# A change to a kernel

A Trainium2 kernel in Tile for eight cores. Each change is traced through the code before it is run; then its result is given, and at the end why.

## The inputs

From the reference program:

~~~python
kernel_name = 'mk_adaln_d1_jaxref_r4_cf851a'
_drawn_inputs = setup_float32
def setup_float32(seed: int=0):
    np.random.seed(seed)
    _w = jnp.asarray
    def _L0_attn_setup():
        import jax, jax.numpy as jnp
        import numpy as np
        B, SQ, H = (2, 512, 512)
        NH = 16
        HN = H // NH
        key = jax.random.key(0)
        ks = jax.random.split(key, 6)
        query = jax.random.normal(ks[0], (B, SQ, H), dtype=jnp.float32)
        k_in = jax.random.normal(ks[1], (B, SQ, H), dtype=jnp.float32)
        v_in = jax.random.normal(ks[2], (B, SQ, H), dtype=jnp.float32)
        Wqkv = jax.random.normal(ks[3], (3 * H, H), dtype=jnp.float32) * (1.0 / np.sqrt(H))
        Wproj = jax.random.normal(ks[4], (H, H), dtype=jnp.float32) * (1.0 / np.sqrt(H))
        bproj = jnp.zeros((H,), dtype=jnp.float32)
        return {'query': query, 'key': k_in, 'value': v_in, 'Wqkv': Wqkv, 'Wproj': Wproj, 'bproj': bproj}
    _L0_attn_in = _L0_attn_setup()
    def _L0_ffn_setup():
        import jax, jax.numpy as jnp
        import numpy as np
        B, S, D, H = (4, 512, 512, 2048)
        def fwht(x):
            orig_shape = x.shape
            n = orig_shape[-1]
            x = x.reshape(-1, n)
            h = 1
            while h < n:
                xb = x.reshape(-1, n // (2 * h), 2, h)
                a = xb[:, :, 0, :]
                b = xb[:, :, 1, :]
                x = jnp.stack([a + b, a - b], axis=2).reshape(-1, n)
                h *= 2
            scale = jnp.asarray(1.0 / np.sqrt(n), dtype=x.dtype)
            return (x * scale).reshape(orig_shape)
        key = jax.random.key(0)
        kx, k1, k2, k3 = jax.random.split(key, 4)
        x = jax.random.normal(kx, (B, S, D), dtype=jnp.float32)
        W1 = jax.random.normal(k1, (H, D), dtype=jnp.float32) * (1.0 / np.sqrt(D))
        W2 = jax.random.normal(k2, (D, H), dtype=jnp.float32) * (1.0 / np.sqrt(H))
        W3 = jax.random.normal(k3, (H, D), dtype=jnp.float32) * (1.0 / np.sqrt(D))
        return {'x': x, 'W1': W1, 'W2': W2, 'W3': W3}
    _L0_ffn_in = _L0_ffn_setup()
    _L0_c = _w((lambda *s: np.random.randn(*s).astype(np.float32) * 0.05)(2, 512))
    _L0_wmod = _w((lambda *s: np.random.randn(*s).astype(np.float32) * 0.05)(512, 6 * 512) * 512 ** (-0.5))
    _d = {'L0_attn_query': _L0_attn_in['query'], 'L0_attn_key': _L0_attn_in['key'], 'L0_attn_value': _L0_attn_in['value'], 'L0_attn_Wqkv': _L0_attn_in['Wqkv'], 'L0_attn_Wproj': _L0_attn_in['Wproj'], 'L0_attn_bproj': _L0_attn_in['bproj'], 'L0_ffn_W1': _L0_ffn_in['W1'], 'L0_ffn_W2': _L0_ffn_in['W2'], 'L0_ffn_W3': _L0_ffn_in['W3'], 'L0_c': _L0_c, 'L0_wmod': _L0_wmod}
    _x0 = _d['L0_attn_query']
    _d['L0_attn_query'] = jax.random.normal(jax.random.fold_in(jax.random.key(0), 1), (2, 2048, 512), dtype=_x0.dtype)
    del _x0
    return _d
def setup_float32(seed=0):
    import zlib
    import numpy as np
    out = dict(_drawn_inputs(seed))
    spreads = {'L0_attn_bproj': (0.0, 1.191)}
    factors = {'L0_attn_Wqkv': 3.951, 'L0_attn_Wproj': 3.93}
    for name, (base, spread) in spreads.items():
        noise = np.random.default_rng([zlib.crc32(name.encode()), seed]).standard_normal(out[name].shape)
        drawn = base * np.exp(spread * noise) if base else spread * noise
        out[name] = jnp.asarray(drawn.astype(out[name].dtype))
    for name, factor in factors.items():
        out[name] = (out[name] * factor).astype(out[name].dtype)
    return out
def setup_inputs():
    return {k: jnp.asarray(v).astype(jnp.bfloat16) for k, v in setup_float32(0).items()}
~~~

## The kernel

This version passes the check below. Parts that the changes do not touch are left out, as marked.

~~~python
import contextlib
import numpy as np
import ml_dtypes
import concourse.bass as bass
import concourse.tile as tile
from concourse import mybir
BF = mybir.dt.bfloat16
F32 = mybir.dt.float32
AF = mybir.ActivationFunctionType
ALU = mybir.AluOpType
ET = mybir.EngineType
GROUPS = [list(range(8))]
NORM = 1.0 / float(np.sqrt(32.0))
SHIFT = 62.0
EPS = 1e-5
PIECES = [(0, 64), (512, 64), (1024, 64), (1536, 64)]
PIECE_OF = [0, 0, 1, 1, 2, 2, 3, 3]
LAST_QC = (1, 3, 5, 7)
def input_shard_spec():
    eight = ("core_a", "core_b", "hbm")
    return {
        "L0_ffn_W1": (eight, None),
        "L0_ffn_W3": (eight, None),
        "L0_ffn_W2": (eight, None),
        "L0_attn_Wproj": (eight, None),
    }
def _hadamard(n):
    h = np.ones((1, 1), np.float32)
    while h.shape[0] < n:
        h = np.block([[h, h], [h, -h]])
    return h
def kernel(tc, ins, outs):
# ... lines 33 to 45 left out
    with contextlib.ExitStack() as st:
        const = st.enter_context(tc.sbuf_pool(name="const", bufs=1))
        work = st.enter_context(tc.sbuf_pool(name="work", bufs=2))
        ppool = st.enter_context(tc.sbuf_pool(name="ppool", bufs=2))
        psum = st.enter_context(tc.psum_pool(name="psum", bufs=1))
        pv = {}
        spool = [None, None]
        rot = [["MA", "MB"], 0]
        held = [None]
        def open_phase(name, banks):
            if spool[0] is not None:
                spool[1].close()
            spool[1] = contextlib.ExitStack()
            spool[0] = spool[1].enter_context(tc.psum_pool(name=name, bufs=1))
            rot[0] = banks
            rot[1] = 0
        slow = {}
        last = [None]
        now = [0]
        pending = {}
        def mtile(shape, dtype, name):
            banks = rot[0]
            order = [banks[(rot[1] + i) % len(banks)] for i in range(len(banks))]
            order = [t for t in order if t != held[0]]
            tag = next((t for t in order if slow.get(t, 0) <= now[0]), order[0])
            rot[1] = banks.index(tag) + 1
            last[0] = tag
            slow.pop(tag, None)
            if tag in pending:
                pending.pop(tag)()
            return (psum if tag in ("MA", "MB") else spool[0]).tile(shape, dtype, name=name, tag=tag)
        def hold():
            held[0] = last[0]
        def release():
            held[0] = None
        st.callback(lambda: spool[1].close())
        open_phase("psA", ["MA", "MC"])
        xb = [const.tile([128, 8, 512], BF, name=f"xb{i}", tag="og", bufs=2) for i in range(2)]
        wm = [const.tile([128, 4, 512], BF, name=f"wm{i}", tag="fw", bufs=2) for i in range(2)]
        wmr = const.tile([128, 4, 256], BF, name="wmr")
        call = const.tile([12, 128], BF, name="call")
        ident = const.tile([128, 128], BF, name="ident")
        had = const.tile([128, 128], BF, name="had")
        bp = const.tile([1, 512], BF, name="bp")
        xr = const.tile([128, 4, 512], BF, name="xr")
        def load_x(eng, n0, n):
            eng.dma_start(
                out=xb[n0 // 8][:, n0 % 8 : n0 % 8 + n, :],
                in_=xf[bass.ds(b_own * 2048 + 128 * n0, 128 * n), :].rearrange("(n p) d -> p n d", p=128),
            )
# ... lines 96 to 104 left out
        WT = const.tile([128, 4, 4, 96], BF, name="WT")
# ... lines 106 to 111 left out
        mhalf = const.tile([128, 4], F32, name="mhalf")
        nc.vector.memset(mhalf[:], -0.5)
        Vaug = const.tile([128, 16, 4, 33], BF, name="Vaug")
        nc.vector.memset(Vaug[:, :, :, 32:33], 1.0)
        ones = const.tile([1, 128], BF, name="ones")
        nc.vector.memset(ones[:], 1.0)
        warm = const.tile([128, 512], BF, name="warm")
        nc.vector.memset(warm[:], 0.0)
        hT = const.tile([128, 4, 2048], BF, name="hT")
        mv = const.tile([128, 16, 2], F32, name="mv")
        KT = const.tile([128, 2048], BF, name="KT")
        QT = const.tile([128, 2048], BF, name="QT")
        WR = const.tile([128, 4, 3, 128], BF, name="WR")
        sT = const.tile([128, 12], BF, name="sT")
        msc = const.tile([128, 8], F32, name="msc")
        def pe_warm(n):
            wt = psum.tile([128, 512], F32, name="wt", tag="PV")
            for _ in range(n):
                nc.tensor.matmul(wt[:], warm[:, 0:128], warm[:], start=True, stop=True)
        xns = {}
        def ln_chunk(j):
            xc = xb[j // 2][:, 4 * (j % 2) : 4 * (j % 2) + 4, :]
            xn = work.tile([128, 4, 512], BF, name="xn")
            stt = work.tile([128, 4, 6], F32, name="stt")
            ve = work.tile([128, 4], F32, name="ve")
            rs = work.tile([128, 4], F32, name="rs")
# ... lines 138 to 152 left out
        def h_chunk(j, engs):
            xn = xns.pop(j)
            for c2 in range(2):
                T = mtile([128, 2, 512], BF, "T")
# ... lines 157 to 178 left out
        def mod_own():
            th = const.tile([12, 128], F32, name="th")
            nc.scalar.activation(out=th[:], in_=call[:], func=AF.Tanh, scale=0.5)
            sl = const.tile([12, 128], F32, name="sl")
            slb = const.tile([12, 128], BF, name="slb")
# ... lines 184 to 202 left out
        def reorder_w():
            for t, eng in ((1, nc.scalar), (0, nc.gpsimd), (2, nc.scalar)):
                o = WR[:, :, t, :].rearrange("p c (i d) -> p c i d", i=4)
                i = WT[:, :, :, 32 * t : 32 * t + 32]
                if eng is nc.scalar:
                    eng.copy(o, i)
                else:
                    eng.tensor_copy(o, i)
        W13s = const.tile([128, 2, 4, 256], BF, name="W13s")
        W2s = const.tile([128, 16, 64], BF, name="W2s")
        Wps = const.tile([128, 4, 64], BF, name="Wps")
        W13 = const.tile([128, 8, 2, 4, 256], BF, name="W13")
        W2g = const.tile([128, 8, 16, 64], BF, name="W2g")
        PM = const.tile([128, 8, 512], BF, name="PM")
        pms = const.tile([128, 512], BF, name="pms")
        ga = const.tile([128, 512], F32, name="ga")
        gb = const.tile([128, 512], F32, name="gb")
        cb1 = const.tile([128, 512], F32, name="cb1")
        sb = const.tile([128, 512], F32, name="sb")
        def broadcast(dst, src, pattern="R p f -> S p R f", stream=None):
            with tc.collective(replica_groups=GROUPS, shared_outs=[dst], sems=1, stream=stream) as cc:
                inc = cc.remote_dma_broadcast_einops(dst, src, remote_sem=cc.sems[0], repeat=pattern)
                cc.wait_inc(cc.sems[0], inc, acquire=[dst])
        def weights_load():
            nc.sync.dma_start_transpose(out=W2s[:], in_=ins["L0_ffn_W2"][:, :])
# ... lines 228 to 238 left out
        W2h = const.tile([128, 16, 64], BF, name="W2h")
        had16 = [None]
        def weights_gp():
            srep = const.tile([128, 4, 2, 64], BF, name="srep")
            cur = W2s
            for s in range(4):
                h = 1 << s
                nxt = const.tile([128, 16, 64], BF if s == 3 else F32, name=f"fw{s}", tag="fw", bufs=2)
# ... lines 247 to 259 left out
        def weights_w13():
            broadcast(
                W13[:].rearrange("p r a b c -> p r (a b c)"), W13s[:].rearrange("p a b c -> p (a b c)")
            )
        def weights_pe():
            srep, cur = had16[0]
            ps_r = mtile([128, 256], F32, "ps_r")
            for k in range(4):
                nc.tensor.matmul(ps_r[:], srep[:, k, :, :], wmr[:, k, :], start=(k == 0), stop=(k == 3))
            nc.vector.tensor_copy(pms[:, 256:512], ps_r[:])
            yield ("c", 1024)
            for hh in range(2):
                ps_h = mtile([128, 8, 64], F32, "ps_h")
                nc.tensor.matmul(ps_h[:], had[:], cur[:, 8 * hh : 8 * hh + 8, :], start=True, stop=True)
                nc.vector.tensor_copy(W2h[:, 8 * hh : 8 * hh + 8, :], ps_h[:])
                yield ("c", 512)
            broadcast(PM[:], pms[:])
            broadcast(W2g[:].rearrange("p r a b -> p r (a b)"), W2h[:].rearrange("p a b -> p (a b)"))
        def weights_post():
            mods = PM[:, :, 256:512].rearrange("p (m h) f -> p m h f", h=2)
            def guard(dst, m):
                sg = work.tile([128, 512], F32, name="sg", tag="tA")
                d = dst[:].rearrange("p (h f) -> p h f", h=2)
                s_ = sg[:].rearrange("p (h f) -> p h f", h=2)
                nc.vector.tensor_scalar(s_, mods[:, m], 0.0, 0.5, op0=ALU.is_ge, op1=ALU.subtract)
                nc.vector.scalar_tensor_tensor(d, mods[:, m], -1.0, mods[:, m], op0=ALU.mult, op1=ALU.max)
                nc.vector.scalar_tensor_tensor(d, d, 0.25, s_, op0=ALU.max, op1=ALU.mult)
            guard(ga, 0)
            guard(gb, 3)
            nc.gpsimd.tensor_copy(sb[:].rearrange("p (h f) -> p h f", h=2), mods[:, 1])
            nc.gpsimd.tensor_scalar(
                cb1[:].rearrange("p (h f) -> p h f", h=2), mods[:, 2], 1.0, None, op0=ALU.add
            )
        def proj_t(t, j, dst):
            for ch in range(4):
                nc.tensor.matmul(
                    dst, WR[:, ch, t, :], hT[:, ch, 512 * j : 512 * j + 512], start=(ch == 0), stop=(ch == 3)
                )
        def k_chunk(j, dst, eng=None):
            proj_t(1, j, dst)
            if eng == "a":
                nc.scalar.copy(KT[:, 512 * j : 512 * j + 512], dst)
            else:
                nc.vector.tensor_copy(KT[:, 512 * j : 512 * j + 512], dst)
        def q_chunk(j, dst, eng=None):
            proj_t(0, j, dst)
            nc.vector.tensor_copy(QT[:, 512 * j : 512 * j + 512], dst)
        def v_chunk(j, dst, eng=None):
            for t in range(4):
                n = 4 * j + t
                for ch in range(4):
                    nc.tensor.matmul(
                        dst[:, 128 * t : 128 * t + 128],
                        hT[:, ch, 128 * n : 128 * n + 128],
                        WR[:, ch, 2, :],
                        start=(ch == 0),
                        stop=(ch == 3),
                    )
            o = Vaug[:, 4 * j : 4 * j + 4, :, 0:32]
            i = dst.rearrange("p (t h d) -> p t h d", t=4, h=4)
            if eng == "a":
                nc.scalar.copy(o, i)
            else:
                nc.vector.tensor_copy(o, i)
        hid = const.tile([128, 16, 128], BF, name="hid")
        units = [
            (qc, ktp, h) for j in range(4) for qc in range(2) for ktp in (2 * j, 2 * j + 1) for h in range(4)
        ]
        units += [(qc, ktp, h) for qc in range(2, 8) for ktp in range(8) for h in range(4)]
        NA = 32
        groups = [units[2 * i : 2 * i + 2] for i in range(NA)]
        i = 2 * NA
        while i < len(units):
            n = 3 if len(groups) % 2 == 0 else 2
            groups.append(units[i : i + n])
            i += n
        NG = len(groups)
        rstat = const.tile([128, 2, 8], F32, name="rstat")
        nc.vector.memset(rstat[:], 1.0)
        send = [const.tile([128, 8, 64], BF, name=f"send{J}") for J in range(4)]
        recv = [const.tile([128, 8, 64], BF, name=f"recv{J}") for J in range(4)]
        P_tiles = {}
        fillers = []
        events = []
        def emit_qk(g):
            us = groups[g]
            S = spool[0].tile([128, len(us), 512], F32, name="S", tag=f"S{g % 2}")
            for kk in range(2):
                for u, (qc, ktp, h) in enumerate(us):
                    kt = 2 * ktp + kk
                    nc.tensor.matmul(
                        S[:, u, 256 * kk : 256 * kk + 256],
                        KT[32 * h : 32 * h + 32, 128 * kt : 128 * kt + 128],
                        QT[32 * h : 32 * h + 32, 256 * qc : 256 * qc + 256],
                        start=True,
                        stop=True,
                    )
            P = ppool.tile([128, len(us), 512], BF, name="P", tag=f"P{g % 2}")
            nc.scalar.activation(out=P[:], in_=S[:], func=AF.Exp, scale=NORM, bias=-SHIFT)
            P_tiles[g] = P
        def emit_pv(g, between=None):
            P = P_tiles.pop(g)
            for u, (qc, ktp, h) in enumerate(groups[g]):
                if ktp == 0 and h == 0:
                    if between is not None:
                        between()
                    pv[qc] = psum.tile([128, 2, 4, 33], F32, name="PV", tag="MB" if qc == 1 else "PV")
                for kk in range(2):
                    for qb in range(2):
                        kt = 2 * ktp + kk
                        nc.tensor.matmul(
                            pv[qc][:, qb, h, :],
                            P[:, u, 256 * kk + 128 * qb : 256 * kk + 128 * qb + 128],
                            Vaug[:, kt, h, :],
                            start=(kt == 0 and h == 0 and qb == 0),
                            stop=(kt == 15 and h == 3 and qb == 1),
                            skip_group_check=True,
                        )
                if ktp == 7 and h == 3:
                    finish_pv(qc)
                    events.append((now[0] + 2, finish_qc, qc))
                    if qc in LAST_QC:
                        events.append((now[0] + 5, start_ffn, PIECE_OF[qc]))
                    if qc in (2, 4):
                        fillers.insert(0, q_filler(qc // 2 + 1))
        def start_ffn(p):
            blocked[0] = 0
            fillers.insert(0, ffn_a(p))
            fillers.append(ffn_b(p, now[0] + 8))
        norm_ctx = {}
        bad = const.tile([128, 16], BF, name="bad")
        bads = const.tile([128, 8, 16], BF, name="bads")
        flag = const.tile([1, 1], mybir.dt.int32, name="flag")
        def guard_send():
            nc.vector.tensor_scalar(bad[:, 0:8], rstat[:, 0, :], 1e30, None, op0=ALU.is_gt)
            nc.vector.tensor_scalar(bad[:, 8:16], rstat[:, 1, :], 1e-30, None, op0=ALU.is_lt)
            broadcast(bads[:], bad[:], stream="bad")
        def guard_flag():
            pb = mtile([1, 128], F32, "pb")
            nc.tensor.matmul(
                pb[:], Vaug[:, 0, 0, 32:33], bads[:].rearrange("p r f -> p (r f)"), start=True, stop=True
            )
            fm = work.tile([1, 1], F32, name="fm", bufs=1)
            nc.vector.tensor_reduce(fm[:], pb[:], axis=mybir.AxisListType.X, op=ALU.max)
            nc.vector.tensor_scalar(flag[:], fm[:], 1.0, None, op0=ALU.min)
        def exact_attention(qt):
            ctx = work.tile([128, 4, 32], BF, name="ctxs", tag="ctx")
            for h in range(4):
                r = slice(32 * h, 32 * h + 32)
                S = spool[0].tile([128, 2048], F32, name="SS", tag="SS")
                for c in range(4):
                    nc.tensor.matmul(
                        S[:, 512 * c : 512 * c + 512],
                        QT[r, 128 * qt : 128 * qt + 128],
                        KT[r, 512 * c : 512 * c + 512],
                        start=True,
                        stop=True,
                    )
                mx = work.tile([128, 1], F32, name="mx", bufs=1)
                nc.vector.tensor_reduce(mx[:], S[:], axis=mybir.AxisListType.X, op=ALU.max)
                nb = work.tile([128, 1], F32, name="nb", bufs=1)
                nc.vector.tensor_scalar(nb[:], mx[:], -NORM, None, op0=ALU.mult)
                P = const.tile([128, 2048], BF, name="Ps", tag="og", bufs=2)
                nc.scalar.activation(out=P[:], in_=S[:], func=AF.Exp, scale=NORM, bias=nb[:])
                PT = const.tile([128, 16, 128], BF, name="PTs", tag="og", bufs=2)
                for k2 in range(2):
                    tp = spool[0].tile([128, 8, 128], BF, name="tps", tag="TT")
                    for k in range(8):
                        kt = 8 * k2 + k
                        nc.tensor.transpose(tp[:, k, :], P[:, 128 * kt : 128 * kt + 128], ident[:])
                    nc.vector.tensor_copy(PT[:, 8 * k2 : 8 * k2 + 8, :], tp[:])
                p = psum.tile([128, 33], F32, name="pvs", tag="PV")
                for kt in range(16):
                    nc.tensor.matmul(p[:], PT[:, kt, :], Vaug[:, kt, h, :], start=(kt == 0), stop=(kt == 15))
                rl = work.tile([128, 1], F32, name="rls", bufs=1)
                nc.vector.reciprocal(rl[:], p[:, 32:33])
                nc.vector.tensor_scalar(ctx[:, h, :], p[:, 0:32], rl[:], None, op0=ALU.mult)
            pt = mtile([128, 128], BF, "pts")
            nc.tensor.transpose(pt[:], ctx[:].rearrange("p h d -> p (h d)"), ident[:])
            s0 = 2 * (qt % 4)
            nc.vector.tensor_copy(send[qt // 4][:, s0 : s0 + 2, :].rearrange("p s t -> p (s t)"), pt[:])
        def finish_pv(qc):
            p = pv.pop(qc)
            rl = work.tile([128, 8], F32, name="rl")
            nc.vector.reciprocal(rl[:], p[:, :, :, 32].rearrange("p a b -> p (a b)"))
            ctx = work.tile([128, 2, 4, 32], BF, name="ctx")
            nc.vector.tensor_tensor(
                ctx[:].rearrange("p a b d -> p (a b) d"),
                p[:, :, :, 0:32].rearrange("p a b d -> p (a b) d"),
                rl[:].unsqueeze(2).to_broadcast([128, 8, 32]),
                ALU.mult,
            )
            nc.vector.tensor_tensor(rstat[:, 0, :], rstat[:, 0, :], rl[:], ALU.max)
            nc.vector.tensor_tensor(rstat[:, 1, :], rstat[:, 1, :], rl[:], ALU.min)
            norm_ctx[qc] = ctx
        def finish_qc(qc):
            ctx = norm_ctx.pop(qc)
            pt = mtile([128, 256], BF, "pt")
            for qb in range(2):
                nc.tensor.transpose(
                    pt[:, 128 * qb : 128 * qb + 128], ctx[:, qb].rearrange("p h d -> p (h d)"), ident[:]
                )
            p = PIECE_OF[qc]
            nc.vector.tensor_copy(
                send[p][:, 4 * (qc % 2) : 4 * (qc % 2) + 4, :].rearrange("p s t -> p (s t)"), pt[:]
            )
            if qc in LAST_QC:
                exchange(p)
        def exchange(p):
            with tc.collective(replica_groups=GROUPS, shared_outs=[recv[p][:]], sems=1) as cc:
                inc = cc.remote_dma_broadcast_einops(
                    recv[p][:], send[p][:], remote_sem=cc.sems[0], rearrange="R p S f -> S p R f"
                )
                cc.wait_inc(cc.sems[0], inc, acquire=[recv[p][:]])
        x2s, h2s = {}, {}
        sides = []
        def ffn_a(J):
            t0 = work.tile([128, 512], F32, name="t0", tag="tA")
            x2 = work.tile([128, 512], F32, name="x2", bufs=3)
            m0 = mtile([128, 512], F32, "m0")
            for ch in range(4):
                nc.tensor.matmul(
                    m0[:],
                    recv[J][:, 2 * ch : 2 * ch + 2, :],
                    PM[:, :, 64 * ch : 64 * ch + 64],
                    start=(ch == 0),
                    stop=False,
                )
            nc.tensor.matmul(m0[:], ones[:], bp[:], start=False, stop=True)
            nc.vector.tensor_tensor(t0[:], m0[:], ga[:], ALU.mult)
            yield ("c", 2560)
            sides.append(ln2(J, t0, x2))
        def ln2(J, t0, x2):
            nc.vector.scalar_tensor_tensor(x2[:], t0[:], 2.0, xr[:, J, :], op0=ALU.mult, op1=ALU.add)
            s6 = work.tile([128, 6], F32, name="s6")
            m2 = work.tile([128, 2], F32, name="m2")
            nc.vector.bn_stats(s6[:], x2[:])
            nc.vector.bn_aggr(m2[:], s6[:])
            v2 = work.tile([128, 1], F32, name="v2")
            r2 = work.tile([128, 1], F32, name="r2")
            nc.vector.tensor_scalar(v2[:], m2[:, 1:2], EPS, None, op0=ALU.add)
            nc.gpsimd.tensor_tensor(r2[:], v2[:], mhalf[:, 0:1], ALU.pow)
            yield
            t1 = work.tile([128, 512], F32, name="t1", tag="tA")
            h2 = work.tile([128, 512], BF, name="h2", bufs=3)
            nc.vector.scalar_tensor_tensor(t1[:], x2[:], m2[:, 0:1], cb1[:], op0=ALU.subtract, op1=ALU.mult)
            nc.vector.scalar_tensor_tensor(h2[:], t1[:], r2[:], sb[:], op0=ALU.mult, op1=ALU.add)
            x2s[J], h2s[J] = x2, h2
            yield
        def ffn_b(J, slot):
            yield ("until", slot)
            x2, h2 = x2s.pop(J), h2s.pop(J)
            T = 64
            mt = mtile([128, 4, 128], BF, "mt")
            for ch in range(4):
                nc.tensor.transpose(mt[:, ch, :], h2[:, 128 * ch : 128 * ch + 128], ident[:])
            h2T = work.tile([128, 4, 128], BF, name="h2T")
            nc.vector.tensor_copy(h2T[:], mt[:])
            yield ("wait", 1)
            nq = 4
            for i in range(16 // nq):
                for w in range(2):
                    dst = mtile([128, nq, 2 * T], F32, ("mg", "mu")[w])
                    hold()
                    for q in range(nq):
                        o = nq * i + q
                        for ch in range(4):
                            nc.tensor.matmul(
                                dst[:, q, :],
                                W13[:, o // 2, w, ch, 128 * (o % 2) : 128 * (o % 2) + 128],
                                h2T[:, ch, :],
                                start=(ch == 0),
                                stop=(ch == 3),
                            )
                        if w == 1 and q == nq // 2 - 1 and mtag in pending:
                            pending.pop(mtag)()
                        if q < nq - 1:
                            yield ("c", 8 * T)
                    if w == 0:
                        mtag = held[0]
                        slow[mtag] = now[0] + 2
                        tt = work.tile([128, nq, 2 * T], F32, name="tt", tag="tt", bufs=2)
                        uu = work.tile([128, nq, 2 * T], F32, name="uu", tag="uu", bufs=2)
                        nc.scalar.activation(out=tt[:], in_=dst[:], func=AF.Tanh, scale=0.5)
                        def gate(uu=uu, tt=tt, mg=dst):
                            nc.vector.scalar_tensor_tensor(uu[:], tt[:], 1.0, mg[:], op0=ALU.add, op1=ALU.mult)
                        pending[mtag] = gate
                    else:
                        nc.vector.tensor_tensor(
                            hid[:, nq * i : nq * i + nq, :], uu[:], dst[:], ALU.mult
                        )
                    release()
                    yield ("c", 8 * T)
            yield ("wait", 1)
            t2 = work.tile([128, 512], F32, name="t2", tag="tA")
            ob = work.tile([128, 512], BF, name="ob")
            nh = 2 if J == 3 else 1
            for hf in range(nh):
                W = 512 // nh
                sl = slice(W * hf, W * hf + W)
                mo = mtile([128, W], F32, "mo")
                hold()
                for o in range(16):
                    nc.tensor.matmul(
                        mo[:],
                        hid[:, o, :],
                        W2g[:, 8 // nh * hf : 8 // nh * (hf + 1), o, :],
                        start=(o == 0),
                        stop=(o == 15),
                    )
                    if o < 15:
                        yield ("c", W)
                release()
                nc.vector.tensor_tensor(t2[:, sl], mo[:], gb[:, sl], ALU.mult)
                nc.vector.scalar_tensor_tensor(
                    ob[:, sl], t2[:, sl], 1.0 / float(np.sqrt(2048.0)), x2[:, sl], op0=ALU.mult, op1=ALU.add
                )
                g_ = const.tile([128, 8, W], BF, name="og", tag="og", bufs=2)
                broadcast(g_[:], ob[:, sl], stream=f"out{hf}")
                q0 = PIECES[J][0]
                for b in range(2):
                    (nc.sync if b == 0 or J < 3 else nc.scalar).dma_start(
                        out=out[b, q0 : q0 + 512, sl].rearrange("(R t) d -> t R d", R=8),
                        in_=g_[64 * b : 64 * b + 64, :, :],
                    )
                yield ("c", W)
        def chunk(j):
            yield from h_chunk(j, "vvvv")
            yield ("wait", 1)
            dst = mtile([128, 512], F32, "mk")
            k_chunk(j, dst[:])
            yield ("c", 2048)
            dst = mtile([128, 512], F32, "mv")
            v_chunk(j, dst[:])
            yield ("c", 2048)
        def q_filler(j):
            q_chunk(j, mtile([128, 512], F32, "mq")[:])
            yield ("c", 2048)
        with tc.manual_schedule(engines={ET.PE, ET.Activation, ET.DVE, ET.Pool}):
            credit = [0.0]
            blocked = [0]
            def dummy(cols):
                w_ = mtile([128, 512], F32, "wd")
                while cols > 0:
                    nc.tensor.matmul(w_[:], warm[:, 0:128], warm[:], start=True, stop=True)
                    cols -= 512
            def fill(slot, budget, floor=0):
                got = 0
                for sd in list(sides):
                    if next(sd, 1) is not None:
                        sides.remove(sd)
                credit[0] = min(credit[0] + budget, budget)
                while fillers and credit[0] > 0 and slot >= blocked[0]:
                    try:
                        kind, v = next(fillers[0])
                    except StopIteration:
                        fillers.pop(0)
                        continue
                    if kind == "wait":
                        blocked[0] = slot + v
                    elif kind == "until":
                        blocked[0] = v
                    else:
                        credit[0] -= v
                        got += v
                if got + 128 <= floor:
                    dummy(floor - got)
            def run_events():
                for e in sorted([e for e in events if e[0] <= now[0]], key=lambda e: e[0]):
                    events.remove(e)
                    e[1](e[2])
            def drain(gen):
                for _ in gen:
                    pass
            def weave(gen, other):
                for v in gen:
                    for o in other:
                        next(o, None)
                    yield v
                drain(other[0])
            mo_ = mod_own()
            l0 = ln_chunk(0)
            for _ in range(3):
                next(l0)
            next(mo_)
            next(l0)
            next(l0)
            pe_warm(30)
            next(mo_)
            drain(l0)
            drain(mo_)
            reorder_w()
            l1 = ln_chunk(1)
            for i, _ in enumerate(h_chunk(0, "avav")):
                if i % 2:
                    pe_warm(3 * i - 1)
                    next(l1, None)
                    next(l1, None)
            S0 = spool[0].tile([128, 2, 512], F32, name="S0", tag="S0")
            S1 = spool[0].tile([128, 2, 512], F32, name="S1", tag="S1")
            k_chunk(0, mtile([128, 512], F32, "mk")[:], "a")
            q_chunk(0, S0[:, 0, :])
            v_chunk(0, S1[:, 0, :], "a")
            weights_load()
            drain(l1)
            wg = weights_gp()
            cur = None
            for g in range(NA + 2):
                now[0] = g
                if g < NA and g % 8 == 0:
                    for f in fillers:
                        drain(f)
                    fillers.clear()
                    j = g // 8 + 1
                    if j < 3:
                        fillers.append(weave(chunk(j), [ln_chunk(j + 1), wg]))
                    elif j == 3:
                        drain(wg)
                        weights_w13()
                        fillers.append(chunk(j))
                    else:
                        fillers.append(weights_pe())
                        fillers.append(q_filler(1))
                if g < NA:
                    emit_qk(g)
                if g >= 2:
                    emit_pv(g - 2)
                run_events()
                if 2 <= g < NA:
                    fill(g, 1000)
            for f in fillers:
                drain(f)
            fillers.clear()
            open_phase("psB", ["MA", "MB"])
            for g in range(NA, NG + 2):
                now[0] = g
                if g == NA + 4:
                    weights_post()
                if g < NG:
                    emit_qk(g)
                filled = []
                def between():
                    filled.append(1)
                    fill(g, 1100, 512)
                if g >= NA + 2:
                    emit_pv(g - 2, between)
                run_events()
                if not filled and g < NG + 1:
                    fill(g, 1100, 512)
            open_phase("psC", ["MA", "MB", "X0", "X1", "X2", "X3", "X4"])
            assert [e[1] for e in sorted(events, key=lambda e: e[0])] == [finish_qc, start_ffn]
            finish_qc(7)
            guard_send()
            rest = [f for f in fillers]
            work_left = (v for f in rest for v in f)
            def run_left(cols):
                got = 0
                for kind, v in work_left:
                    now[0] += 3
                    got += v if kind == "c" else 0
                    if got > cols:
                        break
            for sd in sides:
                drain(sd)
            sides.clear()
            run_left(6000)
            drain(ffn_a(3))
            run_left(512)
            next(sides[0])
            run_left(1536)
            next(sides[0])
            run_left(1e9)
            guard_flag()
            for kind, v in ffn_b(3, 0):
                now[0] += 3
                if kind == "wait":
                    dummy(512 * 2)
        spool[1].close()
        spool[0] = None
        unsafe = nc.values_load(flag[0:1, 0:1], min_val=0, max_val=1)
        with tc.If(unsafe == 1):
            open_phase("psD", ["MA", "MB"])
            slow.clear()
            for qt in range(16):
                exact_attention(qt)
                if qt % 4 == 3:
                    exchange(qt // 4)
            for J in range(4):
                for _ in ffn_a(J):
                    pass
                for _ in sides.pop():
                    pass
                for _ in ffn_b(J, 0):
                    now[0] += 3
            spool[1].close()
            spool[1] = contextlib.ExitStack()
~~~

## The check

Each version is built for the chip and then run in the instruction-level simulator with its race detector on. The run must end, and the outputs must be finite and agree with the reference within bounds. A version can fail by a data race, a semaphore race, a deadlock, NaN or inf, wrong values, a read of memory that it has not written, or a refusal by the build. The simulator fills memory that was never written with NaN and refuses most reads of bytes that still belong to an earlier tile. Tile gives a tile its slot at its first write; tiles of one tag take their slots in the order in which the code first writes them, while other ready work may be reordered; a deadlock over slots is found when the kernel is built.

## Change 1, to the kernel above

~~~diff
--- before.py
+++ after.py
@@ -73,7 +73,7 @@
             slow.pop(tag, None)
             if tag in pending:
                 pending.pop(tag)()
-            return (psum if tag in ("MA", "MB") else spool[0]).tile(shape, dtype, name=name, tag=tag)
+            return (psum if tag == "MA" else spool[0]).tile(shape, dtype, name=name, tag=tag)
         def hold():
             held[0] = last[0]
         def release():
@@ -327,43 +327,41 @@
         ]
         units += [(qc, ktp, h) for qc in range(2, 8) for ktp in range(8) for h in range(4)]
         NA = 32
-        groups = [units[2 * i : 2 * i + 2] for i in range(NA)]
-        i = 2 * NA
-        while i < len(units):
-            n = 3 if len(groups) % 2 == 0 else 2
-            groups.append(units[i : i + n])
-            i += n
-        NG = len(groups)
+        NG = len(units) // 2
+        groups = [units[2 * i : 2 * i + 2] for i in range(NG)]
         rstat = const.tile([128, 2, 8], F32, name="rstat")
         nc.vector.memset(rstat[:], 1.0)
         send = [const.tile([128, 8, 64], BF, name=f"send{J}") for J in range(4)]
         recv = [const.tile([128, 8, 64], BF, name=f"recv{J}") for J in range(4)]
         P_tiles = {}
         fillers = []
+        urgent = []
         events = []
-        def emit_qk(g):
-            us = groups[g]
-            S = spool[0].tile([128, len(us), 512], F32, name="S", tag=f"S{g % 2}")
+        S_tiles = {}
+        def emit_qk(gs, nbuf):
+            for g in gs:
+                S_tiles[g] = spool[0].tile([128, 2, 512], F32, name="S", tag=f"S{g % nbuf}")
             for kk in range(2):
-                for u, (qc, ktp, h) in enumerate(us):
-                    kt = 2 * ktp + kk
-                    nc.tensor.matmul(
-                        S[:, u, 256 * kk : 256 * kk + 256],
-                        KT[32 * h : 32 * h + 32, 128 * kt : 128 * kt + 128],
-                        QT[32 * h : 32 * h + 32, 256 * qc : 256 * qc + 256],
-                        start=True,
-                        stop=True,
-                    )
-            P = ppool.tile([128, len(us), 512], BF, name="P", tag=f"P{g % 2}")
-            nc.scalar.activation(out=P[:], in_=S[:], func=AF.Exp, scale=NORM, bias=-SHIFT)
+                for g in gs:
+                    for u, (qc, ktp, h) in enumerate(groups[g]):
+                        kt = 2 * ktp + kk
+                        nc.tensor.matmul(
+                            S_tiles[g][:, u, 256 * kk : 256 * kk + 256],
+                            KT[32 * h : 32 * h + 32, 128 * kt : 128 * kt + 128],
+                            QT[32 * h : 32 * h + 32, 256 * qc : 256 * qc + 256],
+                            start=True,
+                            stop=True,
+                        )
+        def emit_exp(g):
+            P = ppool.tile([128, 2, 512], BF, name="P", bufs=5)
+            nc.scalar.activation(out=P[:], in_=S_tiles.pop(g)[:], func=AF.Exp, scale=NORM, bias=-SHIFT)
             P_tiles[g] = P
-        def emit_pv(g, between=None):
+        def emit_pv(g):
             P = P_tiles.pop(g)
             for u, (qc, ktp, h) in enumerate(groups[g]):
                 if ktp == 0 and h == 0:
-                    if between is not None:
-                        between()
-                    pv[qc] = psum.tile([128, 2, 4, 33], F32, name="PV", tag="MB" if qc == 1 else "PV")
+                    pool, tag = (spool[0], "MB") if qc == 1 else (psum, "PV")
+                    pv[qc] = pool.tile([128, 2, 4, 33], F32, name="PV", tag=tag)
                 for kk in range(2):
                     for qb in range(2):
                         kt = 2 * ktp + kk
@@ -379,13 +377,12 @@
                     finish_pv(qc)
                     events.append((now[0] + 2, finish_qc, qc))
                     if qc in LAST_QC:
-                        events.append((now[0] + 5, start_ffn, PIECE_OF[qc]))
+                        events.append((now[0] + 6, start_ffn, PIECE_OF[qc]))
                     if qc in (2, 4):
-                        fillers.insert(0, q_filler(qc // 2 + 1))
+                        urgent.append(q_filler(qc // 2 + 1))
         def start_ffn(p):
-            blocked[0] = 0
-            fillers.insert(0, ffn_a(p))
-            fillers.append(ffn_b(p, now[0] + 8))
+            urgent.append(ffn_a(p))
+            fillers.append(ffn_b(p, now[0] + 6))
         norm_ctx = {}
         bad = const.tile([128, 16], BF, name="bad")
         bads = const.tile([128, 8, 16], BF, name="bads")
@@ -454,7 +451,7 @@
             norm_ctx[qc] = ctx
         def finish_qc(qc):
             ctx = norm_ctx.pop(qc)
-            pt = mtile([128, 256], BF, "pt")
+            pt = psum.tile([128, 256], BF, name="pt", tag="PV")
             for qb in range(2):
                 nc.tensor.transpose(
                     pt[:, 128 * qb : 128 * qb + 128], ctx[:, qb].rearrange("p h d -> p (h d)"), ident[:]
@@ -473,6 +470,8 @@
                 cc.wait_inc(cc.sems[0], inc, acquire=[recv[p][:]])
         x2s, h2s = {}, {}
         sides = []
+        posts = []
+        direct = [False]
         def ffn_a(J):
             t0 = work.tile([128, 512], F32, name="t0", tag="tA")
             x2 = work.tile([128, 512], F32, name="x2", bufs=3)
@@ -508,6 +507,8 @@
             yield
         def ffn_b(J, slot):
             yield ("until", slot)
+            while J not in h2s:
+                yield ("wait", 1)
             x2, h2 = x2s.pop(J), h2s.pop(J)
             T = 64
             mt = mtile([128, 4, 128], BF, "mt")
@@ -516,41 +517,40 @@
             h2T = work.tile([128, 4, 128], BF, name="h2T")
             nc.vector.tensor_copy(h2T[:], mt[:])
             yield ("wait", 1)
-            nq = 4
-            for i in range(16 // nq):
+            for i in range(8):
+                m = mtile([128, 2, 2, 128], F32, "mgu")
+                hold()
                 for w in range(2):
-                    dst = mtile([128, nq, 2 * T], F32, ("mg", "mu")[w])
-                    hold()
-                    for q in range(nq):
-                        o = nq * i + q
+                    for q in range(2):
                         for ch in range(4):
                             nc.tensor.matmul(
-                                dst[:, q, :],
-                                W13[:, o // 2, w, ch, 128 * (o % 2) : 128 * (o % 2) + 128],
+                                m[:, w, q, :],
+                                W13[:, i, w, ch, 128 * q : 128 * q + 128],
                                 h2T[:, ch, :],
                                 start=(ch == 0),
                                 stop=(ch == 3),
                             )
-                        if w == 1 and q == nq // 2 - 1 and mtag in pending:
-                            pending.pop(mtag)()
-                        if q < nq - 1:
-                            yield ("c", 8 * T)
-                    if w == 0:
-                        mtag = held[0]
-                        slow[mtag] = now[0] + 2
-                        tt = work.tile([128, nq, 2 * T], F32, name="tt", tag="tt", bufs=2)
-                        uu = work.tile([128, nq, 2 * T], F32, name="uu", tag="uu", bufs=2)
-                        nc.scalar.activation(out=tt[:], in_=dst[:], func=AF.Tanh, scale=0.5)
-                        def gate(uu=uu, tt=tt, mg=dst):
-                            nc.vector.scalar_tensor_tensor(uu[:], tt[:], 1.0, mg[:], op0=ALU.add, op1=ALU.mult)
-                        pending[mtag] = gate
-                    else:
-                        nc.vector.tensor_tensor(
-                            hid[:, nq * i : nq * i + nq, :], uu[:], dst[:], ALU.mult
-                        )
-                    release()
-                    yield ("c", 8 * T)
-            yield ("wait", 1)
+                        if w + q < 2:
+                            yield ("c", 512)
+                release()
+                tt = work.tile([128, 2, 128], F32, name="tt", bufs=2)
+                uu = work.tile([128, 2, 128], F32, name="uu", bufs=2)
+                gu = m
+                if not direct[0]:
+                    gu = work.tile([128, 2, 2, 128], F32, name="gu", bufs=2)
+                    nc.vector.tensor_copy(gu[:], m[:])
+                def post(gu=gu, tt=tt, uu=uu, i=i):
+                    nc.scalar.activation(out=tt[:], in_=gu[:, 0], func=AF.Tanh, scale=0.5)
+                    yield
+                    nc.vector.scalar_tensor_tensor(uu[:], tt[:], 1.0, gu[:, 0], op0=ALU.add, op1=ALU.mult)
+                    nc.vector.tensor_tensor(hid[:, 2 * i : 2 * i + 2, :], uu[:], gu[:, 1], ALU.mult)
+                if direct[0]:
+                    for _ in post():
+                        pass
+                else:
+                    posts.append(post())
+                yield ("c", 512)
+            yield ("wait", 3)
             t2 = work.tile([128, 512], F32, name="t2", tag="tA")
             ob = work.tile([128, 512], BF, name="ob")
             nh = 2 if J == 3 else 1
@@ -598,39 +598,48 @@
         with tc.manual_schedule(engines={ET.PE, ET.Activation, ET.DVE, ET.Pool}):
             credit = [0.0]
             blocked = [0]
+            def drain(gen):
+                for _ in gen:
+                    pass
             def dummy(cols):
                 w_ = mtile([128, 512], F32, "wd")
                 while cols > 0:
                     nc.tensor.matmul(w_[:], warm[:, 0:128], warm[:], start=True, stop=True)
                     cols -= 512
-            def fill(slot, budget, floor=0):
+            def advance(gens):
+                for sd in list(gens):
+                    if next(sd, 1) is not None:
+                        gens.remove(sd)
+            def fill(slot, budget, floor=0, mid=None):
                 got = 0
-                for sd in list(sides):
-                    if next(sd, 1) is not None:
-                        sides.remove(sd)
-                credit[0] = min(credit[0] + budget, budget)
-                while fillers and credit[0] > 0 and slot >= blocked[0]:
+                advance(sides)
+                while got < budget:
+                    if mid is not None and got >= budget // 2:
+                        mid()
+                        mid = None
+                    queue = urgent if urgent and held[0] is None else fillers
+                    if not queue or (queue is fillers and slot < blocked[0]):
+                        break
                     try:
-                        kind, v = next(fillers[0])
+                        kind, v = next(queue[0])
                     except StopIteration:
-                        fillers.pop(0)
+                        queue.pop(0)
                         continue
                     if kind == "wait":
                         blocked[0] = slot + v
                     elif kind == "until":
                         blocked[0] = v
                     else:
-                        credit[0] -= v
                         got += v
-                if got + 128 <= floor:
+                advance(sides)
+                if mid is not None:
+                    mid()
+                if got + 256 <= floor and held[0] is None:
                     dummy(floor - got)
             def run_events():
                 for e in sorted([e for e in events if e[0] <= now[0]], key=lambda e: e[0]):
                     events.remove(e)
                     e[1](e[2])
-            def drain(gen):
-                for _ in gen:
-                    pass
             def weave(gen, other):
                 for v in gen:
                     for o in other:
@@ -681,7 +690,8 @@
                         fillers.append(weights_pe())
                         fillers.append(q_filler(1))
                 if g < NA:
-                    emit_qk(g)
+                    emit_qk([g], 2)
+                    emit_exp(g)
                 if g >= 2:
                     emit_pv(g - 2)
                 run_events()
@@ -690,27 +700,33 @@
             for f in fillers:
                 drain(f)
             fillers.clear()
-            open_phase("psB", ["MA", "MB"])
-            for g in range(NA, NG + 2):
+            open_phase("psB", ["MA"])
+            for g in range(NA, NG + 2, 2):
                 now[0] = g
                 if g == NA + 4:
                     weights_post()
                 if g < NG:
-                    emit_qk(g)
-                filled = []
-                def between():
-                    filled.append(1)
-                    fill(g, 1100, 512)
-                if g >= NA + 2:
-                    emit_pv(g - 2, between)
-                run_events()
-                if not filled and g < NG + 1:
-                    fill(g, 1100, 512)
-            open_phase("psC", ["MA", "MB", "X0", "X1", "X2", "X3", "X4"])
+                    emit_qk([g, g + 1], 3)
+                    emit_exp(g)
+                    ready = list(posts)
+                    advance(ready)
+                    emit_exp(g + 1)
+                    fill(g, 2048, 1024, run_events)
+                    for po in ready:
+                        drain(po)
+                        posts.remove(po)
+                if g > NA:
+                    emit_pv(g - 2)
+                    emit_pv(g - 1)
+            for po in posts:
+                drain(po)
+            posts.clear()
+            direct[0] = True
+            open_phase("psC", ["MA", "X0", "X1", "X2", "X3", "X4", "X5"])
             assert [e[1] for e in sorted(events, key=lambda e: e[0])] == [finish_qc, start_ffn]
             finish_qc(7)
             guard_send()
-            rest = [f for f in fillers]
+            rest = urgent + fillers
             work_left = (v for f in rest for v in f)
             def run_left(cols):
                 got = 0
@@ -738,7 +754,7 @@
         spool[0] = None
         unsafe = nc.values_load(flag[0:1, 0:1], min_val=0, max_val=1)
         with tc.If(unsafe == 1):
-            open_phase("psD", ["MA", "MB"])
+            open_phase("psD", ["MA", "X0"])
             slow.clear()
             for qt in range(16):
                 exact_attention(qt)
~~~

### Trace

1. Hunks in diff order.
   - `mtile`: only tag `MA` comes from `psum`; every other tag comes from the phase pool.
   - Groups: uniformly two units, `NG = len(units) // 2`.
   - New `urgent`, `S_tiles`. `emit_qk(gs, nbuf)` uses tags S0..S2; `emit_exp` uses P with bufs=5.
   - `emit_pv`: `between` is gone; the qc 1 tile has tag MB in `spool[0]`, all others tag PV in `psum`.
   - Events: `start_ffn` at +6; ffn_a and q_filler go to `urgent`.
   - `finish_qc`: `pt` moves from `mtile` to `psum` tag PV.
   - `ffn_b`: waits for `h2s`; one `m` bank holds both gate and up; `gu` copy, `post` generators, `direct`.
   - `fill`: two queues, a `mid` callback, a different floor rule.
   - Phase A call sites: `emit_qk([g], 2)` and `emit_exp(g)`.
   - Phase B: step 2, banks `["MA"]`, three S tags, events run inside `fill`, `emit_pv` twice at the end of a trip.
   - Phase C banks MA, X0..X5; phase D banks MA, X0.

2. Is there room in PSUM? The Trainium skill's PSUM page gives 8 banks of 2 KiB per partition. `psum` holds MA and PV, 2 banks. Phase A adds S0 and S1 (2×512 fp32 each, 2 banks each), MC and MB: 2+4+1+1 = 8. Phase B adds S0, S1, S2: 2+6 = 8. Phase C adds X0..X5: 8. Phase D adds SS (4 banks), TT (1) and X0 (1): 8. Everything fits, with none spare.

3. Does SBUF grow? P was 2×3072 + 2×2048 = 10240 bytes and is now 5×2048 = 10240. `tt` and `uu` went from 2×2×2048 = 8192 to 2×2×1024 = 4096, and `gu` adds 2×2048 = 4096. The net change is zero.

4. Group contents. The first 64 units are qc 0 and 1: for each j, eight units (four groups) of qc 0, then eight of qc 1. For j=3, qc 0 is in groups 24..27 and qc 1 in groups 28..31. Unit (1, 7, 3) is the last of group 31. From unit 64, each qc has 32 units or 16 groups: qc 2 is 32..47, qc 3 is 48..63, qc 7 is 112..127. NG = 256/2 = 128, so the pair `[g, g + 1]` never runs past the end.

5. Can `mtile` be called with MA held while psB has only that bank? `order` would be empty and `order[0]` would raise an exception. In `fill`, `queue = urgent if urgent and held[0] is None else fillers` leaves only the holder, `fillers[0]`, running. New fillers are appended behind it, and `dummy` requires `held[0] is None`. The callback reaches `finish_qc`, which no longer uses `mtile`, and `start_ffn`, which only queues generators. Those lines close it. At the move to psC a held MA merely drops out of seven banks.

6. The P and S rotations. A trip of phase B writes P for g and g+1, and then `emit_pv(g - 2)` and `emit_pv(g - 1)` read the previous pair. At most four P tiles are live, against five slots. S with three tags: trip 32 uses S2 and S0 (32%3=2, 33%3=0), trip 34 uses S1 and S2, trip 36 uses S0 and S1. Each reuse waits only for an exp already issued, such as S2 in trip 34 for exp(32). No cycle here.

7. Now `pt = psum.tile([128, 256], BF, name="pt", tag="PV")`. That tag has one slot, since `psum` has bufs=1, and the same slot holds `pv[qc]` for every qc except 1. The question is whether `pt` is ever first written while a `pv` accumulation is open. First case, qc 0: its last group is 27, and `emit_pv(27)` runs at g=29. `finish_pv(0)` issues its reads there and `emit_pv` queues `finish_qc` for 31. At g=31 `run_events` writes `pt`. Only pv[1], tag MB, is open. PV is released by DVE reads already issued, so this case is sound.

8. Middle case, qc 2: its last group 47 comes from `emit_pv(g - 1)` at g=48, so the event is for 50. At g=50 `fill(g, 2048, 1024, run_events)` runs before `emit_pv(48)` opens pv[3]. There `pt` takes PV between two accumulations. The same holds for qc 3..6, each ending on an even trip. For qc 7, the last trip is g=128, and `finish_qc(7)` is called directly after it with no pv open.

9. The boundary case, qc 1. Phase A runs `for g in range(NA + 2)`, to g=33. `emit_pv(31)` is issued at g=33 with `now[0]` = 33, so the event is `(35, finish_qc, 1)`. Phase B starts again at g=32:
   - g=32: `now[0]`=32 and 35 > 32, so no event. `if g > NA` is false, so no PV work.
   - g=34: `now[0]`=34 and 35 > 34, so no event. Then `emit_pv(32)` meets ktp 0, h 0 of qc 2 and opens pv[2] in `psum` tag PV; its matmuls are the first writes. `emit_pv(33)` continues it.
   - g=36: 35 <= 36, so `finish_qc(1)` runs from inside `fill`. Its transposes are the first writes of `pt`, tag PV.
   pv[2] is still accumulating. Groups 34..47 remain, and its readers in `finish_pv(2)` appear only at g=48.

10. Does anything let that order resolve? `pt` needs the slot of pv[2]. That slot is free only after the reciprocal and multiply of `finish_pv(2)`, which need the matmuls of group 47. Those are TensorE instructions written after the transposes of `pt`, and `with tc.manual_schedule(engines={ET.PE, ET.Activation, ET.DVE, ET.Pool})` puts PE under the written order. Could the hardware pass the transposes? The Trainium skill's TensorE page says that matmuls remain in program order and only weight loads are pulled ahead; a transpose is a matmul mode. So the transposes wait for pv[2]'s release, and that release waits for matmuls behind them. The cycle closes and does not depend on timing.

11. Is the MB move a second fault? pv[1] lives in psA's pool, and its reads in `finish_pv(1)` are issued at g=33, before `open_phase("psB", ["MA"])`. `finish_qc(1)` reads only the SBUF `ctx`. No fault there.

12. Remaining places. `post` reads `gu`, written by the DVE copy before the post was queued; `hid` is written before `mo` because drained posts precede the end of `yield ("wait", 3)`: a post queued in trip g is drained in g+2, and the wait moves the next filler work to at least g+4. The `while J not in h2s` test keeps `pop` safe. The event assertion holds: after g=128 only (130, finish_qc, 7) and (134, start_ffn, 3) are left. Operands of `post` are in SBUF, or in one PSUM tile per instruction when direct, legal for ScalarE and VectorE. The left-out part of `ffn_b` is the rest of its unchanged code and does not bear on the cycle.

13. Weighing. Space, P and S slots, the held bank and the posts all close. Step 9 leaves one fault, certain on the written PE order: `pt` of qc 1 asks for the single PV slot at g=36 while pv[2], opened at g=34, needs later PE work to finish. The slot wait prevents overwriting, so wrong values would not be reached first. The forecast is a slot deadlock, expected when the kernel is built.

Verdict before the run: it deadlocks (chance of passing: 4 in 100).

### Result

The version deadlocked.

~~~text
concourse.bass_interp.DeadlockException: Deadlock detected!
Tile pt_1181 (needed by I-1182, InstMatmult from kernel.py::456) is waiting for a slot of tag 'PV' of pool 'psum' (bufs=1); all of that tag's slots are held by PV_1140.
If the tiles on a line above must be live at the same time, raise bufs= for their tag or give some of them another tag.
Core 0, ins I-1183, InstMatmult from kernel.py::456 deadlocked waiting for instruction I-1182, InstMatmult from kernel.py::456 to start in instruction I-1183
Core 0, ins I-1184, InstTensorCopy from kernel.py::460 deadlocked waiting for instruction I-1183, InstMatmult from kernel.py::456 to complete in instruction I-1184
Core 0, ins I-1184, InstTensorCopy from kernel.py::460 deadlocked waiting for instruction I-1182, InstMatmult from kernel.py::456 to complete in instruction I-1184
Core 0, ins I-1187, InstRemoteDMABroadcastHostgenTriggerAnt from kernel.py::467 deadlocked waiting for instruction I-1184, InstTensorCopy from kernel.py::460 to complete in instruction I-1187
Core 0, ins I-1188, InstRemoteWaitInc from kernel.py::470 deadlocked waiting for instruction I-1187, InstRemoteDMABroadcastHostgenTriggerAnt from kernel.py::467 to complete in instruction I-1188
Core 0, ins I-1190, InstMatmult from kernel.py::607 deadlocked waiting for instruction I-1183, InstMatmult from kernel.py::456 to start in instruction I-1190
Core 0, ins I-1191, InstMatmult from kernel.py::607 deadlocked waiting for instruction I-1190, InstMatmult from kernel.py::607 to start in instruction I-1191
Core 0, ins I-1192, InstMatmult from kernel.py::368 deadlocked waiting for instruction I-1191, InstMatmult from kernel.py::607 to start in instruction I-1192
Core 0, ins I-1193, InstMatmult from kernel.py::368 deadlocked waiting for instruction I-1192, InstMatmult from kernel.py::368 to start in instruction I-1193
Core 0, ins I-1194, InstMatmult from kernels/kernel.p
~~~

## Trying a fix

Step 9 found it: pt_1181 is the `pt` of `finish_qc(1)` at g=36, and PV_1140 is pv[2], opened at g=34. A repair must run that event before `emit_pv(32)`. Delay 1 makes it due at 34, inside the preceding `fill`, and costs no bank.

~~~diff
--- before.py
+++ after.py
@@ -376,5 +376,5 @@
                 if ktp == 7 and h == 3:
                     finish_pv(qc)
-                    events.append((now[0] + 2, finish_qc, qc))
+                    events.append((now[0] + 1, finish_qc, qc))
                     if qc in LAST_QC:
                         events.append((now[0] + 6, start_ffn, PIECE_OF[qc]))
~~~

With qc 1 due at 34, its transposes precede the first write of pv[2]. For qc 0 the event moves to 30, while only pv[1] in MB is open. For qc 2 to 6 it is due on an odd count and still runs on the next even trip. The final events, 129 and 134, keep the asserted order. PSUM stays at 8 banks. The remaining risk is a hidden fault in the reworked `ffn_b` or `fill`. Chance of passing: 87 in 100.

The patched version passed the check.

The run confirms that event date 34 puts `pt` before pv[2], and that the forecast's hidden fault did not show; the patched version was not run on a chip. The patch cures the fault: `pt` takes the slot first, and pv[2] waits for the copy out of `pt`, which needs nothing from pv[2]. The words "must run that event before `emit_pv(32)`" above are too strict. Another tag for `pt`, as the message offers, would also remove this wait. With `psum` and the three S tags filling all 8 banks of psB, that tag would have to share a bank already given out, for example MA, which `ffn_b` may be holding. It gives up one trip between `finish_pv` and the transposes for qc 0 and 1; for qc 2 to 6 the trip is unchanged. No other place needs mending, though PV still has one slot.

## Why change 1 failed

A tag can have no more tiles live at once than its `bufs`, and a tile stays live until its last access, read or write. The line `pt = psum.tile([128, 256], BF, name="pt", tag="PV")` therefore has to run between two accumulations in PV, as the message's advice on `bufs` implies.

Before the change `pt` came from `mtile`, whose banks in the phases that call `finish_qc` were MA with MC, MA with MB, or the seven of psC, and never PV. The event then did not have to fall between two accumulations in PV.

On a chip. The build stops while the instructions are being ordered, so no program exists and nothing reaches a chip.

The trace in hindsight. The forecast was right, by the right cause. Steps 9 and 10 decided it: the first dates the event against the two loops, the second closes the cycle through PE order.

Step 12 speaks loosely of "The left-out part of `ffn_b`". Only the diff leaves out its unchanged rest; the kernel above prints `ffn_b` whole, and the verdict did not rest on it.

The patched version passed with the rest of the change left in, which agrees with steps 11 and 12, where no second fault was found.

To carry over. When a change moves a short-lived tile onto the only slot of a long accumulation's tag, date each use against the accumulation's open and last read, especially where one loop hands events over to a loop with another start and step.
